# A change to a kernel

A Trainium2 kernel in raw Bass. Each change is traced through the code before it is run; then its result is given, and at the end why.

## The inputs

From the reference program:

~~~python
kernel_name = 'mk_early_fusion_d1_tok_img256_r4_0eaefa'
~~~

The reference program's inputs, by name, type and shape:

~~~text
x: float32 [16, 3, 224, 224]
txt: float32 [16, 32, 64]
L0_tok_W_embed: float32 [192, 64]
L0_tok_b_embed: float32 [64]
L0_tok_W_gcn: float32 [3, 64, 64]
L0_tok_b_gcn: float32 [3, 64]
L0_tok_W_out: float32 [64, 64]
L0_tok_b_out: float32 [64]
L0_tok_edge_index: int32 [2, 3024]
L0_attn_Wqkv: float32 [64, 192]
L0_attn_Wout: float32 [64, 64]
L0_attn_bout: float32 [64]
L0_attn_gamma: float32 [64]
L0_attn_beta: float32 [64]
L0_ffn_gate_w: float32 [64, 16]
L0_ffn_gate_b: float32 [16]
L0_ffn_w1: float32 [16, 64, 128]
L0_ffn_b1: float32 [16, 128]
L0_ffn_w2: float32 [16, 128, 64]
L0_ffn_b2: float32 [16, 64]
L0_ffn_gamma: float32 [64]
L0_ffn_beta: float32 [64]
~~~

## The kernel

This version passes the check below. Parts that the changes do not touch are left out, as marked.

~~~python
from contextlib import ExitStack
import math
import numpy as np
import concourse.bass as bass
from concourse import mybir
from concourse.alu_op_type import AluOpType as ALU
ACT = mybir.ActivationFunctionType
AX = mybir.AxisListType
F32 = mybir.dt.float32
F16 = mybir.dt.float16
BF16 = mybir.dt.bfloat16
I32 = mybir.dt.int32
GRID, PATCH, CH = 28, 8, 3
NODES = GRID * GRID
D = 64
TXT = 32
SEQ = NODES + TXT
IMAGES = 16
PAIRS = IMAGES // 2
HEADS, DH = 8, 8
TB = 112
NB = NODES // TB
TOK = SEQ // HEADS
NC = SEQ // TOK
LASTIMG = NODES - (NC - 1) * TOK
HALF = NODES // 2
RUN = PATCH // 2
KE = 2 * 2 * CH * PATCH
LAYERS = 3
EXPERTS, FF = 16, 128
GROUP = 4 * TOK
TMPS = 3
STEPS = 4 * EXPERTS
UNITS = STEPS // 2
REACH = GRID
EPS = 1e-5
SCALE = float(D) ** -0.5
TINY = 2.0 ** -60
HUGE = 3.0e38
def window(t):
    return max(0, TB * t - REACH), min(NODES, TB * (t + 1) + REACH)
LENGTH = {
    "embed": 28, "embed_copy": 12, "node_mix": 16, "node_copy": 12, "aggregate": 22, "graph_relu": 12, "tokens": 20,
    "tokens_copy": 14, "ln_center": 25, "ln_square": 12, "ln_var": 15, "ln_rstd": 28, "ln_apply": 13, "x1_turn": 10,
    "x1_copy": 13, "keys": 16, "keys_max": 11, "keys_exp": 12, "keys_turn": 12, "keys_copy": 13, "kx": 20,
    "kx_copy": 5, "kq": 5, "kq_mask": 6, "vkq": 5, "vkq_copy": 5, "heads": 20, "heads_copy": 6, "heads_turn": 10,
    "heads_turned": 13, "attn_out": 20, "attn_bias": 14, "residual": 26, "x2_split": 24, "x2_turn": 15,
    "x2_copy": 14, "logits": 15, "top2_a": 32, "top2_b": 32, "top2_exp": 5, "top2_c": 20, "gates_turn": 5,
    "gates_copy": 5, "bias2": 20, "base": 13,
}
HANDOVER = {("pe", "dve"): 8, ("pe", "act"): 8, ("dve", "pe"): 20, ("act", "pe"): 20, ("dve", "act"): 25,
            ("act", "dve"): 5, ("dve", "pool"): 5, ("pool", "dve"): 10}
def spread(steps, first, last):
    at, t = [], 0
    for k, (what, where, idx) in enumerate(steps):
        at.append(t)
        t += LENGTH[what]
        if k + 1 < len(steps):
            t += HANDOVER.get((where, steps[k + 1][1]), 0)
    return [(what, where, idx, first + a * (last - first) // at[-1]) for (what, where, idx), a in zip(steps, at)]
def graph_schedule():
    steps = [("embed", "pe", 0), ("embed", "pe", 1), ("embed_copy", "dve", 0)]
    for layer in range(LAYERS):
        steps += [("node_mix", "pe", layer), ("node_copy", "dve", layer), ("aggregate", "pe", layer),
                  ("graph_relu", "act", layer)]
    steps += [("tokens", "pe", 0), ("tokens_copy", "dve", 0)]
    return spread(steps, 0, STEPS - 2)
def attention_schedule():
    steps = [("ln_center", "dve", 0), ("ln_square", "act", 0), ("ln_var", "dve", 0), ("ln_rstd", "pool", 0),
             ("ln_apply", "dve", 0)]
    steps += [("x1_turn", "pe", 0), ("x1_copy", "act", 0), ("keys", "pe", 0), ("keys_max", "dve", 0),
              ("keys_exp", "act", 0), ("keys_turn", "pe", 0), ("keys_copy", "dve", 0), ("kx", "pe", 0),
              ("kx_copy", "dve", 0), ("kq", "pe", 0), ("kq_mask", "dve", 0), ("vkq", "pe", 0),
              ("vkq_copy", "dve", 0), ("heads", "pe", 0), ("heads_copy", "dve", 0), ("heads_copy", "act", 1),
              ("heads_turn", "pe", 0), ("heads_turned", "act", 0), ("attn_out", "pe", 0),
              ("attn_bias", "dve", 0)]
    steps += [("ln_center", "dve", 1), ("ln_square", "act", 1), ("ln_var", "dve", 1), ("ln_rstd", "pool", 1),
              ("ln_apply", "dve", 1), ("residual", "dve", 0)]
    steps += [("ln_center", "dve", 2), ("ln_square", "act", 2), ("ln_var", "dve", 2), ("ln_rstd", "pool", 2),
              ("ln_apply", "dve", 2)]
    steps += [("x2_split", "dve", 0), ("x2_turn", "pe", 0), ("x2_copy", "act", 0), ("logits", "pe", 0),
              ("top2_a", "dve", 0), ("top2_b", "dve", 0), ("top2_exp", "act", 0), ("top2_c", "dve", 0),
              ("gates_turn", "pe", 0), ("gates_copy", "dve", 0), ("bias2", "pe", 0), ("base", "dve", 0)]
    return spread(steps, 0, STEPS - 2)
def final_schedule():
    steps = []
    for b, first in ((0, STEPS // 2 + 1), (1, 1)):
        for what, where, lag in (("f_center", "dve", 0), ("f_square", "act", 3), ("f_var", "dve", 4),
                                 ("f_rstd", "pool", 5), ("f_apply", "dve", 8), ("f_gamma", "pool", 10),
                                 ("f_beta", "pool", 12), ("f_residual", "pool", 14)):
            steps.append((what, where, b, first + lag))
    return steps
def build(nc, x, txt, W_embed, b_embed, W_gcn, b_gcn, W_out, b_out, edges, Wqkv, Wout, bout, ga, ba,
          gate_w, gate_b, w1, b1, w2, b2, gf, bf, c_ident, c_iota, c_node, c_mask, c_pos, out):
    E = edges.shape[1]
    EP = 126
    EC = E // EP
    assert EP * EC == E
    with ExitStack() as ctx:
        def sb(name, shape, dt=F32):
            return ctx.enter_context(nc.sbuf_tensor(name, shape, dt))
        def sem(name):
            return ctx.enter_context(nc.semaphore(name))
        F = ctx.enter_context(nc.psum_tensor("front", [128, 4, 512], F32))
        Z = ctx.enter_context(nc.psum_tensor("hidden_ps", [128, 2, 512], F32))
        O = ctx.enter_context(nc.psum_tensor("expert_ps", [128, 2, 512], F32))
# ... lines 107 to 148 left out
        def carve(area, shape, dt=F32):
            n = int(np.prod(shape[1:])) * (4 if dt == F32 else 2) // 4
            v = area[0][0:shape[0], area[1]:area[1] + n]
            area[1] += n
            if dt != F32:
                v = v.bitcast(dt)
            names = "abcde"[:len(shape) - 1]
            return v.rearrange(f"p ({' '.join(names)}) -> p {' '.join(names)}", **dict(zip(names, shape[1:])))
        def over(shape, dt=F32):
            n = int(np.prod(shape[1:])) * (4 if dt == F32 else 2) // 4
            for area in shared:
                if area[1] + n <= area[0].shape[1]:
                    return carve(area, shape, dt)
            alone.append(sb(f"alone_{len(alone)}", shape, dt))
            return alone[-1]
# ... lines 164 to 181 left out
        X = over([TB, NB, 2 * D])
        H = over([128, NODES])
        hL = sb("hL", [TOK, NC, 2, D])
        hb = over([TOK, NC, 2, D])
        xc = over([TOK, 2 * NC, D])
        sq = over([TOK, 2 * NC, D])
        st = sb("st", [TOK, LAYERS, 5, 2 * NC])
# ... lines 189 to 193 left out
        ET = over([128, NC, TOK])
        Ek = over([TOK, NC, 128])
        kx = over([128, 128])
        kq = over([128, 128])
        vkq = over([128, 128])
        zh = Ek.rearrange("p c f -> p (c f)").rearrange("p (h t e) -> p h t e", h=2 * HEADS, t=NC)
        zT = ET
        yL = x1
        yn = over([TOK, NC, 2, D])
        x2s = over([TOK, NC, 2, 2, D], F16)
# ... lines 204 to 209 left out
        x2 = over([TOK, 2, NC, 2, D])
        hres = over([TOK, 2, NC, 2, D])
        x2T = sb("x2T", [128, 2, 2, SEQ], F16)
        gate = over([TOK, 2, 2 * NC, EXPERTS])
        base = over([TOK, 2, 2, NC, D])
# ... lines 215 to 217 left out
        ys = over([TOK, NC, D])
        fxc = over([TOK, NC, D])
        fst = sb("fst", [TOK, 5, NC])
# ... lines 221 to 250 left out
        counts = {
# ... lines 252 to 256 left out
            "zT_ready": 2, "attn_ps": 2, "attn": 2, "gam": 1, "hbeta": 1, "hres": 1, "x2_parts": 2, "x2_turned": 2, "x2T_ready": 2,
            "logits_ps": 2, "top2": 16, "top2b": 1, "top2_exp": 1, "gates": 4, "gates_turned": 1, "gates_ready": 1, "bias2_ps": 2,
            "base": 2,
            "hidden_ps": STEPS, "hidden": STEPS, "outputs_ps": UNITS, "gated": UNITS, "added": UNITS - 4,
            "folded": 4, "summed": 4, "f_stat": 6, "f_centred": 2, "f_squared": 2, "f_variance": 2, "f_rstd": 2,
            "f_normed": 2, "f_gamma": 2, "f_beta": 2, "final": 2, "stored": 32,
        }
        sems = {k: sem("s_" + k) for k in counts}
        def after(eng, name, p, k):
            v = p * counts[name] + k
            if isinstance(v, int) and v <= 0:
                return
            eng.wait_ge(sems[name], v)
        def bc(ap, n):
            return ap.unsqueeze(2).to_broadcast([ap.shape[0], ap.shape[1], n])
        def rows(ap, g):
            return ap.unsqueeze(1).to_broadcast([ap.shape[0], g, ap.shape[1]])
        def flat(ap):
            return ap.rearrange("p c b d -> p (c b) d")
        def bank16(i):
            return F[:, i, :].bitcast(F16)
        block = ctx.enter_context(nc.Block())
        @block.sync
        def _(sp):
            def row_bc(dst, src, n):
                return sp.dma_start(dst[0:TOK, :], src.partition_broadcast(TOK))
# ... lines 283 to 285 left out
            def load_images(p):
                after(sp, "embedded", p, 0)
                for sh in range(2):
                    for b in range(2):
                        src = x[bass.ds(2 * p + b, 1)].rearrange("o c (i h) w -> (o c) h i w", h=PATCH)
                        w = GRID * PATCH - RUN * sh
                        for c in range(CH):
                            r = PATCH * (CH * (2 * sh + b) + c)
                            sp.dma_start(xt[r:r + PATCH, :, 0:w], src[c, :, :, RUN * sh:]
                                         ).then_inc(sems["x_in"], 16)
# ... lines 296 to 320 left out
            def load_text(p):
                after(sp, "hbeta", p, 0)
                after(sp, "centred", p, 1 - 3)
                for b in range(2):
                    sp.dma_start(hL[LASTIMG:TOK, NC - 1, b, :], txt[bass.ds(2 * p + b, 1)].rearrange("o t d -> (o t) d")
                                 ).then_inc(sems["txt_in"], 16)
            def store(p, b):
                after(sp, "final", p, b + 1)
                sp.dma_start(out[bass.ds(2 * p + b, 1)].rearrange("o (c t) d -> (o t) c d", t=TOK), fin[:, b]
                             ).then_inc(sems["stored"], 16)
# ... lines 331 to 342 left out
            for p in range(PAIRS - 4, PAIRS):
                if p > PAIRS - 4:
                    store(p, 0)
                store(p, 1)
            sp.wait_ge(sems["stored"], 32 * PAIRS)
        def run(eng, name, front_step, ffn_step, final_step):
            graph, attention, final = graph_schedule(), attention_schedule(), final_schedule()
            def body(ahead, front, par, ffn, fpar, tail):
                for n in range(STEPS):
                    if ffn is not None:
                        ffn_step(ffn, fpar, n)
                        for what, where, b, slot in final:
                            if where == name and slot == n and b == 0:
                                final_step(what, ffn, fpar, b)
                    if tail:
                        finish(ffn - 1, 1 - fpar, n)
                    for pair, steps in ((front, attention), (ahead, graph)):
                        if pair is not None:
                            for what, where, idx, slot in steps:
                                if where == name and slot == n:
                                    front_step(what, idx, pair, par)
            def finish(p, fpar, n):
                for what, where, b, slot in final:
                    if where == name and slot == n and b == 1:
                        final_step(what, p, fpar, b)
            body(0, None, None, None, None, False)
            body(1, 0, 0, None, None, False)
            body(2, 1, 1, 0, 0, False)
            with eng.Fori(0, (PAIRS - 4) // 2) as i:
                body(2 * i + 3, 2 * i + 2, 0, 2 * i + 1, 1, True)
                body(2 * i + 4, 2 * i + 3, 1, 2 * i + 2, 0, True)
            body(PAIRS - 1, PAIRS - 2, 0, PAIRS - 3, 1, True)
            body(None, PAIRS - 1, 1, PAIRS - 2, 0, True)
            body(None, None, None, PAIRS - 1, 1, True)
            for n in range(STEPS):
                finish(PAIRS - 1, 1, n)
        NW = 2 * 11 + 7
        @block.tensor
        def _(pe):
# ... lines 382 to 411 left out
            def count(q, t, n0, n1, inc):
                if q >= 4:
                    pe.wait_ge(s_adj, inc * (q - 3))
                for j in range(EC):
                    mm(F[0:TB, q % 4, 0:n1 - n0], hot[:, 0, j, TB * t:TB * (t + 1)], hot[:, 1, j, n0:n1],
                       start=(j == 0), stop=False)
                mm(F[0:TB, q % 4, 0:n1 - n0], self_hot[:, 0, 0:TB], self_hot[:, t, n0:n1], start=False, stop=True
                   ).then_inc(s_cnt, inc)
# ... lines 420 to 524 left out
                            t.then_inc(sems["heads_turned"], 1)
# ... lines 526 to 559 left out
            def hidden(p, par, n):
                g, e = divmod(n, EXPERTS)
                if n == 0:
                    after(pe, "x2T_ready", p, 2)
                    if isinstance(p, int) and p == 0:
                        pe.wait_ge(s_w1s, 2)
                after(pe, "hidden", p, n - 1)
                for part in range(2):
                    m = mm(Z[:, n % 2, 0:GROUP], w1s[:, part, e, :],
                           x2T[:, par, g // 2, GROUP * (g % 2):GROUP * (g % 2 + 1)],
                           start=(part == 0), stop=(part == 1))
                m.then_inc(sems["hidden_ps"], 1)
            def ffn_step(p, par, n):
                if n == 0:
                    hidden(p, par, 0)
                    hidden(p, par, 1)
                if n + 2 < STEPS:
                    hidden(p, par, n + 2)
                u = n // 2
                if n % 2 == 0:
                    after(pe, "gated", p, u - 1)
                after(pe, "hidden", p, n + 1)
                for c in range(4):
                    m = mm(O[0:TOK, u % 2, 128 * c + D * (n % 2):128 * c + D * (n % 2 + 1)],
                           hid[:, n % 4, TOK * c:TOK * (c + 1)], w2s[:, n % EXPERTS, :], start=True, stop=True)
                if n % 2:
                    m.then_inc(sems["outputs_ps"], 1)
            run(pe, "pe", front_step, ffn_step, None)
        @block.scalar
        def _(act):
            act.wait_ge(s_w1p, 1)
            act.copy(w1s[:, 0].rearrange("p (h e) f -> p h (e f)", h=2), O[:].bitcast(F16)).then_inc(s_w1s, 1)
            act.wait_ge(s_w1p, 2)
            act.copy(w1s[:, 1].rearrange("p (h e) f -> p h (e f)", h=2), Z[:].bitcast(F16)).then_inc(s_w1s, 1)
            act.wait_ge(s_wcopy, 3)
            def front_step(what, idx, p, par):
                if what == "graph_relu":
                    for h in range(2):
                        after(act, "aggregated", p, 2 * idx + h + 1)
                        act.activation(H[:, HALF * h:HALF * (h + 1)], F[:, h, 0:HALF], ACT.Relu,
                                       bias=bg[:, idx:idx + 1]).then_inc(sems["graph"], 1)
                elif what == "ln_square":
                    after(act, "centred", p, idx + 1)
                    act.activation(sq[:], xc[:], ACT.Square).then_inc(sems["squared"], 1)
                elif what == "x1_copy":
                    for h in range(2):
                        after(act, "x1_turned", p, h + 1)
                        act.copy(x1T[:, 4 * h:4 * h + 4, :].rearrange("p c t -> p (c t)"), F[:, 2 + h, 0:GROUP]
                                 ).then_inc(sems["x1T_ready"], 1)
                elif what == "keys_exp":
                    after(act, "kmax", p, 1)
                    act.activation(ET[:].rearrange("p (h c) t -> p h (c t)", h=2), F[:, 2:4, 0:GROUP], ACT.Exp,
                                   bias=kneg[:], accum_out=ksum[:]).then_inc(sems["kexp"], 1)
                elif what == "heads_copy":
                    after(act, "heads_ps", p, 2)
                    act.copy(zh[:, :, 4:8, :].rearrange("p h t e -> p t h e"),
                             F[0:TOK, 3, :].rearrange("p (t h e) -> p t h e", t=4, e=DH)).then_inc(sems["heads_b"], 1)
                elif what == "heads_turned":
                    for h in range(2):
                        after(act, "heads_turned", p, h + 1)
                        act.copy(zT[:, 4 * h:4 * h + 4, :].rearrange("p c t -> p (c t)"), F[:, 2 + h, 0:GROUP]
                                 ).then_inc(sems["zT_ready"], 1)
                elif what == "x2_copy":
                    for b in range(2):
                        after(act, "x2_turned", p, b + 1)
                        act.copy(x2T[:, par, b, :], bank16(2 + b)[:, 0:SEQ]).then_inc(sems["x2T_ready"], 1)
                elif what == "top2_exp":
                    after(act, "top2", p, 10)
                    act.activation(tv[:, 5], tv[:, 4], ACT.Exp).then_inc(sems["top2_exp"], 1)
            def ffn_step(p, par, n):
                after(act, "hidden_ps", p, n + 1)
                after(act, "outputs_ps", p, n // 2 - 1)
                act.activation(hid[:, n % 4, :], Z[:, n % 2, 0:GROUP], ACT.Relu,
                               bias=b1s[:, n % EXPERTS:n % EXPERTS + 1]).then_inc(sems["hidden"], 1)
            def final_step(what, p, par, b):
                if what == "f_square":
                    after(act, "f_centred", p, b + 1)
                    after(act, "stored", p, 0)
                    act.activation(fin[:, b], fxc[:], ACT.Square).then_inc(sems["f_squared"], 1)
            run(act, "act", front_step, ffn_step, final_step)
        @block.vector
        def _(dve):
# ... lines 642 to 712 left out
            def weigh(q, t, n0, n1, inc):
                dve.wait_ge(s_cnt, inc * (q + 1))
                dve.scalar_tensor_tensor(adj[:, t, n0:n1], F[0:TB, q % 4, 0:n1 - n0], dsrc[:, t:t + 1],
                                         dinv[:, n0:n1], ALU.mult, ALU.mult).then_inc(s_adj, inc)
# ... lines 717 to 719 left out
            with dve.Else():
                for t in range(NB):
                    weigh(t, t, *window(t), 2)
            def ln_center(src, dst_c, stats, groups, p, k, pre):
                base_n = 3 * k
                dve.tensor_reduce(stats[:, 0, 0:groups], src, AX.X, ALU.add).then_inc(sems[pre + "stat"], 1)
                after(dve, pre + "stat", p, base_n + 1)
                ts(stats[:, 1, 0:groups], stats[:, 0, 0:groups], -1.0 / D, None, ALU.mult
                   ).then_inc(sems[pre + "stat"], 1)
                after(dve, pre + "stat", p, base_n + 2)
                tt(dst_c, src, bc(stats[:, 1, 0:groups], D), ALU.add).then_inc(sems[pre + "centred"], 1)
            def ln_var(sqv, stats, groups, p, k, pre):
                after(dve, pre + "squared", p, k + 1)
                dve.tensor_reduce(stats[:, 2, 0:groups], sqv, AX.X, ALU.add).then_inc(sems[pre + "stat"], 1)
                after(dve, pre + "stat", p, 3 * k + 3)
                ts(stats[:, 3, 0:groups], stats[:, 2, 0:groups], 1.0 / D, EPS, ALU.mult, ALU.add
                   ).then_inc(sems[pre + "variance"], 1)
            def front_step(what, idx, p, par):
# ... lines 738 to 745 left out
                        tt(H[:, n], F[:, h, 0:HALF], pos[:, n], ALU.add).then_inc(sems["embed"], 1)
# ... lines 747 to 753 left out
                elif what == "tokens_copy":
# ... lines 755 to 759 left out
                    tt(flat(hL[:, 0:4]), F[0:TOK, 0, :].rearrange("p (c d) -> p c d", d=D), bt, ALU.add
                       ).then_inc(sems["tokens"], 1)
                    tt(flat(hL[:, 4:7]), F[0:TOK, 1, 0:384].rearrange("p (c d) -> p c d", d=D), bt[:, 0:6], ALU.add
                       ).then_inc(sems["tokens"], 1)
                    tt(hL[0:LASTIMG, 7], F[0:LASTIMG, 1, 384:512].rearrange("p (c d) -> p c d", d=D),
                       bt[0:LASTIMG, 0:2], ALU.add).then_inc(sems["tokens"], 1)
                elif what == "ln_center":
                    if idx == 0:
                        after(dve, "tokens", p, 3)
                        src = flat(hL[:])
                    elif idx == 1:
                        after(dve, "attn", p, 2)
                        src = flat(yL[:])
                    else:
                        after(dve, "hres", p, 1)
                        src = flat(hres[:, par])
                    ln_center(src, xc[:], st[:, idx], 2 * NC, p, idx, "")
                elif what == "ln_var":
                    ln_var(sq[:], st[:, idx], 2 * NC, p, idx, "")
                elif what == "ln_apply":
# ... lines 780 to 809 left out
                elif what == "attn_bias":
                    for b in range(2):
                        after(dve, "attn_ps", p, b + 1)
                        tt(yL[:, :, b, :], F[0:TOK, 2 + b, :].rearrange("p (c d) -> p c d", d=D), rows(batt[:], NC),
                           ALU.add).then_inc(sems["attn"], 1)
                elif what == "residual":
                    after(dve, "normed", p, 2)
                    tt(flat(yn[:]), flat(yn[:]), rows(ga_b[:], 2 * NC), ALU.mult).then_inc(sems["gam"], 1)
                    after(dve, "gam", p, 1)
                    after(dve, "hbeta", p, 1)
                    after(dve, "final", p - 2, 2)
                    tt(flat(hres[:, par]), flat(yn[:]), flat(hb[:]), ALU.add).then_inc(sems["hres"], 1)
                elif what == "x2_split":
                    after(dve, "normed", p, 3)
                    v = x2[:, par]
                    cp(x2s[:, :, :, 0, :], v).then_inc(sems["x2_parts"], 1)
                    after(dve, "x2_parts", p, 1)
                    tt(x2s[:, :, :, 1, :], v, x2s[:, :, :, 0, :], ALU.subtract).then_inc(sems["x2_parts"], 1)
                elif what == "top2_a":
                    for b in range(2):
                        after(dve, "logits_ps", p, b + 1)
                        dve.tensor_reduce(lg[:, NC * b:NC * (b + 1), :],
                                          F[0:TOK, 2 + b, 0:48 * NC].rearrange("p (c u e) -> p c e u", u=3, e=EXPERTS),
                                          AX.X, ALU.add).then_inc(sems["top2"], 1)
                    after(dve, "top2", p, 2)
                    tt(lg[:], lg[:], rows(gateb[:], 2 * NC), ALU.add).then_inc(sems["top2"], 1)
                    after(dve, "top2", p, 3)
                    top(lg, 0, p, 3)
                elif what == "top2_b":
                    dve.scalar_tensor_tensor(lg2[:], ohot[:, 0], -HUGE, lg[:], ALU.mult, ALU.add
                                             ).then_inc(sems["top2"], 1)
                    after(dve, "top2", p, 8)
                    dve.tensor_reduce(tv[:, 1], lg2[:], AX.X, ALU.max).then_inc(sems["top2"], 1)
                    after(dve, "top2", p, 9)
                    tt(tv[:, 4], tv[:, 1], tv[:, 0], ALU.subtract).then_inc(sems["top2"], 1)
                    tt(hit[:, 1], lg2[:], bc(tv[:, 1], EXPERTS), ALU.is_equal).then_inc(sems["top2"], 1)
                    after(dve, "top2", p, 11)
                    tt(hit[:, 1], hit[:, 1], rows(rev[:], 2 * NC), ALU.mult).then_inc(sems["top2"], 1)
                    after(dve, "top2", p, 12)
                    dve.tensor_reduce(tv[:, 3], hit[:, 1], AX.X, ALU.max).then_inc(sems["top2"], 1)
                    after(dve, "top2", p, 13)
                    tt(ohot[:, 1], hit[:, 1], bc(tv[:, 3], EXPERTS), ALU.is_equal).then_inc(sems["top2"], 1)
                elif what == "top2_c":
                    after(dve, "top2_exp", p, 1)
                    ts(tv[:, 6], tv[:, 5], 1.0, None, ALU.add).then_inc(sems["top2"], 1)
                    after(dve, "top2", p, 15)
                    dve.reciprocal(tv[:, 7], tv[:, 6]).then_inc(sems["top2"], 1)
# ... lines 857 to 870 left out
                           ALU.add).then_inc(sems["base"], 1)
            def top(src, k, p, n0):
                dve.tensor_reduce(tv[:, k], src[:], AX.X, ALU.max).then_inc(sems["top2"], 1)
                after(dve, "top2", p, n0 + 1)
                tt(hit[:, k], src[:], bc(tv[:, k], EXPERTS), ALU.is_equal).then_inc(sems["top2"], 1)
                after(dve, "top2", p, n0 + 2)
                tt(hit[:, k], hit[:, k], rows(rev[:], 2 * NC), ALU.mult).then_inc(sems["top2"], 1)
                after(dve, "top2", p, n0 + 3)
                dve.tensor_reduce(tv[:, 2 + k], hit[:, k], AX.X, ALU.max).then_inc(sems["top2b"], 1)
                after(dve, "top2b", p, 1)
                tt(ohot[:, k], hit[:, k], bc(tv[:, 2 + k], EXPERTS), ALU.is_equal).then_inc(sems["top2"], 1)
                after(dve, "top2", p, n0 + 4)
            def ffn_step(p, par, n):
                if n % 2 == 1:
                    u = n // 2
                    g, ep = divmod(u, 8)
                    after(dve, "outputs_ps", p, u + 1)
                    gv = gate[:, par, 4 * g:4 * g + 4, 2 * ep:2 * ep + 2]
                    gv = gv.unsqueeze(3).to_broadcast([TOK, 4, 2, D])
                    src = O[0:TOK, u % 2, :].rearrange("p (c e d) -> p c e d", c=4, e=2)
                    if ep == 0:
                        after(dve, "folded", p, g - 1)
                        dst = acc[:, g % 2]
                    else:
                        after(dve, "added", p, 7 * g + ep - TMPS)
                        dst = tmp[:, (7 * g + ep) % TMPS].rearrange("p (c e d) -> p c e d", c=4, e=2)
                    tt(dst, src, gv, ALU.mult).then_inc(sems["gated"], 1)
            def final_step(what, p, par, b):
                if what == "f_center":
                    after(dve, "summed", p, 2 * b + 2)
                    ln_center(ys[:], fxc[:], fst, NC, p, b, "f_")
                elif what == "f_var":
                    ln_var(fin[:, b], fst, NC, p, b, "f_")
                elif what == "f_apply":
                    after(dve, "f_rstd", p, b + 1)
                    tt(fxc[:], fxc[:], bc(fst[:, 4, 0:NC], D), ALU.mult).then_inc(sems["f_normed"], 1)
            run(dve, "dve", front_step, ffn_step, final_step)
        @block.gpsimd
        def _(pool):
            tt = pool.tensor_tensor
            for w in (wemb, wg, wtok, wk, wq, wv, watt, b2d):
                m = pool.memset(w[:], 0.0)
            m.then_inc(s_wz, 1)
            pool.memset(one16[:], 1.0).then_inc(s_oned, 1)
            pool.memset(ones[:], 1.0).then_inc(s_oned, 1)
            pool.memset(mhalf[:], -0.5).then_inc(s_half, 1)
            for e in range(EXPERTS):
                m = pool.memset(rev[:, e:e + 1], float(EXPERTS - e))
            m.then_inc(s_half, 1)
            pool.wait_ge(s_half, 2)
            pool.wait_ge(s_deg, 1)
            tt(dsrc[:], degc[:], mhalf[0:TB, 0:NB], ALU.pow).then_inc(s_dsrc, 1)
            pool.wait_ge(s_w, 16 * NW)
            def front_step(what, idx, p, par):
                if what == "ln_rstd":
                    after(pool, "variance", p, idx + 1)
                    tt(st[:, idx, 4], st[:, idx, 3], mhalf[0:TOK, 0:2 * NC], ALU.pow).then_inc(sems["rstd"], 1)
                    if idx == 0:
                        after(pool, "hres", p, 0)
                        tt(flat(hb[:]), flat(hL[:]), rows(ba_b[:], 2 * NC), ALU.add).then_inc(sems["hbeta"], 1)
            def ffn_step(p, par, n):
                if n % 2 == 1:
                    u = n // 2
                    g, ep = divmod(u, 8)
                    if ep:
                        a = acc[:, g % 2].rearrange("p c e d -> p (c e d)")
                        after(pool, "gated", p, u + 1)
                        after(pool, "added", p, 7 * g + ep - 1)
                        tt(a, a, tmp[:, (7 * g + ep) % TMPS], ALU.add).then_inc(sems["added"], 1)
                    if ep == 7:
                        b, h = g // 2, g % 2
                        after(pool, "added", p, 7 * (g + 1))
                        if h == 0:
                            after(pool, "f_centred", p, b)
                        dst = ys[:, 4 * h:4 * h + 4, :]
                        tt(dst, acc[:, g % 2, :, 0, :], acc[:, g % 2, :, 1, :], ALU.add).then_inc(sems["folded"], 1)
                        after(pool, "folded", p, g + 1)
                        tt(dst, dst, base[:, par, b, 4 * h:4 * h + 4, :], ALU.add).then_inc(sems["summed"], 1)
            def final_step(what, p, par, b):
                if what == "f_rstd":
                    after(pool, "f_variance", p, b + 1)
                    tt(fst[:, 4, 0:NC], fst[:, 3, 0:NC], mhalf[0:TOK, 0:NC], ALU.pow).then_inc(sems["f_rstd"], 1)
                elif what == "f_gamma":
                    after(pool, "f_normed", p, b + 1)
                    tt(fxc[:], fxc[:], rows(gf_b[:], NC), ALU.mult).then_inc(sems["f_gamma"], 1)
                elif what == "f_beta":
                    after(pool, "f_gamma", p, b + 1)
                    tt(fxc[:], fxc[:], rows(bf_b[:], NC), ALU.add).then_inc(sems["f_beta"], 1)
                elif what == "f_residual":
                    after(pool, "f_beta", p, b + 1)
                    tt(fin[:, b], fxc[:], hres[:, par, :, b, :], ALU.add).then_inc(sems["final"], 1)
            run(pool, "pool", front_step, ffn_step, final_step)
# ... lines 963 to 976 left out
_INS = ["x", "txt", "L0_tok_W_embed", "L0_tok_b_embed", "L0_tok_W_gcn", "L0_tok_b_gcn", "L0_tok_W_out",
# ... lines 978 to 980 left out
def kernel(**inputs):
# ... lines 982 to 985 left out
    for name in _INS:
        a = np.ascontiguousarray(inputs[name])
        arrays["in_" + name] = a
        args.append(nc.dram_tensor("in_" + name, a.shape, mybir.dt.from_np(a.dtype), kind="ExternalInput").ap())
    for name, a in constants().items():
        arrays["const_" + name] = a
        args.append(nc.dram_tensor("const_" + name, a.shape, mybir.dt.from_np(a.dtype), kind="ExternalInput").ap())
    out = nc.dram_tensor("out_0", (IMAGES, SEQ, D), F32, kind="ExternalOutput").ap()
# ... lines 994 to 997 left out
~~~

## The check

Each version is built for the chip and then run in the instruction-level simulator with its race detector on. The run must end, and the outputs must be finite and agree with the reference within bounds. A version can fail by a data race, a semaphore race, a deadlock, NaN or inf, wrong values, a read of memory that it has not written, or a refusal by the build. The simulator fills memory that was never written with NaN and refuses most reads of bytes that still belong to an earlier tile. The race detector takes semaphore waits and drains, with what follows from them, as order. Queue order serves between TensorE's matmuls and transposes, except in the row-tile case below; on another engine it does not order a compute instruction's write after an earlier compute instruction's read, whatever the distance. It also counts as data races, when nothing orders them, two engines on one PSUM bank and 32-partition quadrant, reads included; two matmuls from different row tiles of one tiling mode into one bank and quadrant; and two Pool instructions in which different Q7 cores both read or both write the same 16 partitions, the cores being counted from each operand's start partition. A wait on an engine's compute instruction covers its earlier compute instructions. Most reads of SBUF or PSUM bytes last written under another tensor's name are refused, padding included.

## Change 1, to the kernel above

~~~diff
--- before.py
+++ after.py
@@ -40,56 +40,72 @@
 def window(t):
     return max(0, TB * t - REACH), min(NODES, TB * (t + 1) + REACH)
 LENGTH = {
-    "embed": 28, "embed_copy": 12, "node_mix": 16, "node_copy": 12, "aggregate": 22, "graph_relu": 12, "tokens": 20,
-    "tokens_copy": 14, "ln_center": 25, "ln_square": 12, "ln_var": 15, "ln_rstd": 28, "ln_apply": 13, "x1_turn": 10,
-    "x1_copy": 13, "keys": 16, "keys_max": 11, "keys_exp": 12, "keys_turn": 12, "keys_copy": 13, "kx": 20,
-    "kx_copy": 5, "kq": 5, "kq_mask": 6, "vkq": 5, "vkq_copy": 5, "heads": 20, "heads_copy": 6, "heads_turn": 10,
-    "heads_turned": 13, "attn_out": 20, "attn_bias": 14, "residual": 26, "x2_split": 24, "x2_turn": 15,
-    "x2_copy": 14, "logits": 15, "top2_a": 32, "top2_b": 32, "top2_exp": 5, "top2_c": 20, "gates_turn": 5,
-    "gates_copy": 5, "bias2": 20, "base": 13,
+    "embed": 26, "embed_copy": 11, "node_mix": 15, "node_copy": 12, "aggregate": 21, "graph_relu": 11, "tokens": 17,
+    "tokens_copy": 13, "ln_sum": 12, "ln_sub": 14, "ln_square": 10, "ln_var": 14, "ln_rstd": 29, "ln_apply": 12,
+    "hbeta": 25, "x1_turn": 8, "x1_copy": 9, "keys": 14, "keys_max": 10, "keys_exp": 10, "keys_turn": 9,
+    "keys_copy": 12, "kx": 17, "kx_copy": 3, "kq": 3, "kq_mask": 4, "vkq": 3, "vkq_copy": 3, "heads": 17,
+    "heads_copy": 6, "heads_turn": 8, "heads_turned": 9, "attn_out": 17, "attn_bias": 13, "res_gamma": 12,
+    "res_beta": 12, "x2_hi": 6, "x2_lo": 12, "x2_turn": 14, "x2_copy": 15, "logits": 10, "top2_sum": 14,
+    "top2_a": 18, "top2_b": 12, "top2_c": 13, "top2_exp": 3, "top2_d": 14, "gates_turn": 3, "gates_copy": 3,
+    "bias2": 9, "base": 13,
+    "f_sum": 6, "f_sub": 8, "f_square": 5, "f_var": 8, "f_rstd": 16, "f_apply": 6, "f_gamma": 12, "f_beta": 12,
+    "f_residual": 12,
 }
-HANDOVER = {("pe", "dve"): 8, ("pe", "act"): 8, ("dve", "pe"): 20, ("act", "pe"): 20, ("dve", "act"): 25,
-            ("act", "dve"): 5, ("dve", "pool"): 5, ("pool", "dve"): 10}
-def spread(steps, first, last):
-    at, t = [], 0
-    for k, (what, where, idx) in enumerate(steps):
-        at.append(t)
-        t += LENGTH[what]
-        if k + 1 < len(steps):
-            t += HANDOVER.get((where, steps[k + 1][1]), 0)
-    return [(what, where, idx, first + a * (last - first) // at[-1]) for (what, where, idx), a in zip(steps, at)]
-def graph_schedule():
-    steps = [("embed", "pe", 0), ("embed", "pe", 1), ("embed_copy", "dve", 0)]
+HANDOVER = {("pe", "dve"): 10, ("pe", "act"): 10, ("dve", "pe"): 20, ("act", "pe"): 20, ("dve", "act"): 25,
+            ("act", "dve"): 10, ("dve", "pool"): 10, ("pool", "dve"): 15}
+SLOT = 15.5
+SHARE = {"pe": 1.6, "dve": 1.3, "act": 1.5, "pool": 1.7}
+LAST = STEPS - 2
+def schedule():
+    graph = [("embed", "pe", 0), ("embed", "pe", 1), ("embed_copy", "dve", 0)]
     for layer in range(LAYERS):
-        steps += [("node_mix", "pe", layer), ("node_copy", "dve", layer), ("aggregate", "pe", layer),
+        graph += [("node_mix", "pe", layer), ("node_copy", "dve", layer), ("aggregate", "pe", layer),
                   ("graph_relu", "act", layer)]
-    steps += [("tokens", "pe", 0), ("tokens_copy", "dve", 0)]
-    return spread(steps, 0, STEPS - 2)
-def attention_schedule():
-    steps = [("ln_center", "dve", 0), ("ln_square", "act", 0), ("ln_var", "dve", 0), ("ln_rstd", "pool", 0),
-             ("ln_apply", "dve", 0)]
-    steps += [("x1_turn", "pe", 0), ("x1_copy", "act", 0), ("keys", "pe", 0), ("keys_max", "dve", 0),
-              ("keys_exp", "act", 0), ("keys_turn", "pe", 0), ("keys_copy", "dve", 0), ("kx", "pe", 0),
-              ("kx_copy", "dve", 0), ("kq", "pe", 0), ("kq_mask", "dve", 0), ("vkq", "pe", 0),
-              ("vkq_copy", "dve", 0), ("heads", "pe", 0), ("heads_copy", "dve", 0), ("heads_copy", "act", 1),
-              ("heads_turn", "pe", 0), ("heads_turned", "act", 0), ("attn_out", "pe", 0),
-              ("attn_bias", "dve", 0)]
-    steps += [("ln_center", "dve", 1), ("ln_square", "act", 1), ("ln_var", "dve", 1), ("ln_rstd", "pool", 1),
-              ("ln_apply", "dve", 1), ("residual", "dve", 0)]
-    steps += [("ln_center", "dve", 2), ("ln_square", "act", 2), ("ln_var", "dve", 2), ("ln_rstd", "pool", 2),
-              ("ln_apply", "dve", 2)]
-    steps += [("x2_split", "dve", 0), ("x2_turn", "pe", 0), ("x2_copy", "act", 0), ("logits", "pe", 0),
-              ("top2_a", "dve", 0), ("top2_b", "dve", 0), ("top2_exp", "act", 0), ("top2_c", "dve", 0),
-              ("gates_turn", "pe", 0), ("gates_copy", "dve", 0), ("bias2", "pe", 0), ("base", "dve", 0)]
-    return spread(steps, 0, STEPS - 2)
-def final_schedule():
-    steps = []
-    for b, first in ((0, STEPS // 2 + 1), (1, 1)):
-        for what, where, lag in (("f_center", "dve", 0), ("f_square", "act", 3), ("f_var", "dve", 4),
-                                 ("f_rstd", "pool", 5), ("f_apply", "dve", 8), ("f_gamma", "pool", 10),
-                                 ("f_beta", "pool", 12), ("f_residual", "pool", 14)):
-            steps.append((what, where, b, first + lag))
-    return steps
+    graph += [("tokens", "pe", 0), ("tokens_copy", "dve", 0)]
+    def norm(k):
+        return [("ln_sum", "dve", k), ("ln_sub", "dve", k), ("ln_square", "act", k), ("ln_var", "dve", k),
+                ("ln_rstd", "pool", k), ("ln_apply", "dve", k)]
+    attention = norm(0)
+    attention += [("x1_turn", "pe", 0), ("x1_copy", "act", 0), ("keys", "pe", 0), ("keys_max", "dve", 0),
+                  ("keys_exp", "act", 0), ("keys_turn", "pe", 0), ("keys_copy", "dve", 0), ("kx", "pe", 0),
+                  ("kx_copy", "dve", 0), ("kq", "pe", 0), ("kq_mask", "dve", 0), ("vkq", "pe", 0),
+                  ("vkq_copy", "dve", 0), ("heads", "pe", 0), ("heads_copy", "dve", 0), ("heads_copy", "act", 1),
+                  ("heads_turn", "pe", 0), ("heads_turned", "act", 0), ("attn_out", "pe", 0),
+                  ("attn_bias", "dve", 0)]
+    attention += norm(1) + [("res_gamma", "dve", 0), ("res_beta", "dve", 0)] + norm(2)
+    attention += [("x2_hi", "dve", 0), ("x2_lo", "dve", 0), ("x2_turn", "pe", 0), ("x2_copy", "act", 0),
+                  ("logits", "pe", 0), ("top2_sum", "dve", 0), ("top2_a", "dve", 0), ("top2_b", "dve", 0),
+                  ("top2_exp", "act", 0), ("top2_c", "dve", 0), ("top2_d", "dve", 0),
+                  ("gates_turn", "pe", 0), ("gates_copy", "dve", 0), ("bias2", "pe", 0), ("base", "dve", 0)]
+    def final(b):
+        return [("f_sum", "dve", b), ("f_sub", "dve", b), ("f_square", "act", b), ("f_var", "dve", b),
+                ("f_rstd", "pool", b), ("f_apply", "dve", b), ("f_gamma", "pool", b), ("f_beta", "pool", b),
+                ("f_residual", "pool", b)]
+    half = STEPS // 2
+    hbeta = [("hbeta", "pool", 0)]
+    chains = [final(1), final(0), attention, graph, hbeta]
+    begin = [1.5 * SLOT, (half + 1.5) * SLOT, 0, 0, 8 * SLOT]
+    def total(chain):
+        return sum(LENGTH[w] for w, _, _ in chain) + sum(HANDOVER.get((a[1], b[1]), 0) for a, b in zip(chain, chain[1:]))
+    even = [0, 0, 0.95 * LAST * SLOT / total(attention), 0.95 * LAST * SLOT / total(graph), 0]
+    ready, spent, at = list(begin), [0.0] * 5, [0] * 5
+    busy = dict.fromkeys(SHARE, 0.0)
+    out = [[] for _ in chains]
+    while any(at[c] < len(chains[c]) for c in range(5)):
+        start, c = min((max(ready[c], busy[chains[c][at[c]][1]], even[c] * spent[c]), c)
+                       for c in range(5) if at[c] < len(chains[c]))
+        what, where, idx = chains[c][at[c]]
+        out[c].append((what, where, idx, start))
+        at[c] += 1
+        pause = HANDOVER.get((where, chains[c][at[c]][1]), 0) if at[c] < len(chains[c]) else 0
+        ready[c] = start + LENGTH[what] + pause
+        spent[c] += LENGTH[what] + pause
+        busy[where] = start + LENGTH[what] * SHARE[where]
+    ends = max(steps[-1][3] for steps in out)
+    scale = min(1.0, LAST * SLOT / ends)
+    final1, final0, attention, graph, hbeta = [[(w, e, i, int(t * scale / SLOT)) for w, e, i, t in steps]
+                                               for steps in out]
+    return final1, final0, attention + hbeta, graph
 def build(nc, x, txt, W_embed, b_embed, W_gcn, b_gcn, W_out, b_out, edges, Wqkv, Wout, bout, ga, ba,
           gate_w, gate_b, w1, b1, w2, b2, gf, bf, c_ident, c_iota, c_node, c_mask, c_pos, out):
     E = edges.shape[1]
@@ -257,7 +273,7 @@
             "zT_ready": 2, "attn_ps": 2, "attn": 2, "gam": 1, "hbeta": 1, "hres": 1, "x2_parts": 2, "x2_turned": 2, "x2T_ready": 2,
             "logits_ps": 2, "top2": 16, "top2b": 1, "top2_exp": 1, "gates": 4, "gates_turned": 1, "gates_ready": 1, "bias2_ps": 2,
             "base": 2,
-            "hidden_ps": STEPS, "hidden": STEPS, "outputs_ps": UNITS, "gated": UNITS, "added": UNITS - 4,
+            "hidden_ps": STEPS, "hidden": STEPS, "outputs_ps": STEPS, "gated": UNITS, "added": UNITS - 4,
             "folded": 4, "summed": 4, "f_stat": 6, "f_centred": 2, "f_squared": 2, "f_variance": 2, "f_rstd": 2,
             "f_normed": 2, "f_gamma": 2, "f_beta": 2, "final": 2, "stored": 32,
         }
@@ -346,25 +362,23 @@
                 store(p, 1)
             sp.wait_ge(sems["stored"], 32 * PAIRS)
         def run(eng, name, front_step, ffn_step, final_step):
-            graph, attention, final = graph_schedule(), attention_schedule(), final_schedule()
+            final1, final0, attention, graph = schedule()
+            def put(steps, step, n, p, par):
+                for what, where, idx, slot in steps:
+                    if where == name and slot == n:
+                        step(what, idx, p, par)
             def body(ahead, front, par, ffn, fpar, tail):
                 for n in range(STEPS):
                     if ffn is not None:
                         ffn_step(ffn, fpar, n)
-                        for what, where, b, slot in final:
-                            if where == name and slot == n and b == 0:
-                                final_step(what, ffn, fpar, b)
                     if tail:
-                        finish(ffn - 1, 1 - fpar, n)
-                    for pair, steps in ((front, attention), (ahead, graph)):
-                        if pair is not None:
-                            for what, where, idx, slot in steps:
-                                if where == name and slot == n:
-                                    front_step(what, idx, pair, par)
-            def finish(p, fpar, n):
-                for what, where, b, slot in final:
-                    if where == name and slot == n and b == 1:
-                        final_step(what, p, fpar, b)
+                        put(final1, final_step, n, ffn - 1, 1 - fpar)
+                    if ffn is not None:
+                        put(final0, final_step, n, ffn, fpar)
+                    if front is not None:
+                        put(attention, front_step, n, front, par)
+                    if ahead is not None:
+                        put(graph, front_step, n, ahead, par)
             body(0, None, None, None, None, False)
             body(1, 0, 0, None, None, False)
             body(2, 1, 1, 0, 0, False)
@@ -375,7 +389,7 @@
             body(None, PAIRS - 1, 1, PAIRS - 2, 0, True)
             body(None, None, None, PAIRS - 1, 1, True)
             for n in range(STEPS):
-                finish(PAIRS - 1, 1, n)
+                put(final1, final_step, n, PAIRS - 1, 1)
         NW = 2 * 11 + 7
         @block.tensor
         def _(pe):
@@ -582,8 +596,7 @@
                 for c in range(4):
                     m = mm(O[0:TOK, u % 2, 128 * c + D * (n % 2):128 * c + D * (n % 2 + 1)],
                            hid[:, n % 4, TOK * c:TOK * (c + 1)], w2s[:, n % EXPERTS, :], start=True, stop=True)
-                if n % 2:
-                    m.then_inc(sems["outputs_ps"], 1)
+                m.then_inc(sems["outputs_ps"], 1)
             run(pe, "pe", front_step, ffn_step, None)
         @block.scalar
         def _(act):
@@ -628,10 +641,10 @@
                     act.activation(tv[:, 5], tv[:, 4], ACT.Exp).then_inc(sems["top2_exp"], 1)
             def ffn_step(p, par, n):
                 after(act, "hidden_ps", p, n + 1)
-                after(act, "outputs_ps", p, n // 2 - 1)
+                after(act, "outputs_ps", p, n - 3)
                 act.activation(hid[:, n % 4, :], Z[:, n % 2, 0:GROUP], ACT.Relu,
                                bias=b1s[:, n % EXPERTS:n % EXPERTS + 1]).then_inc(sems["hidden"], 1)
-            def final_step(what, p, par, b):
+            def final_step(what, b, p, par):
                 if what == "f_square":
                     after(act, "f_centred", p, b + 1)
                     after(act, "stored", p, 0)
@@ -720,13 +733,13 @@
             with dve.Else():
                 for t in range(NB):
                     weigh(t, t, *window(t), 2)
-            def ln_center(src, dst_c, stats, groups, p, k, pre):
-                base_n = 3 * k
+            def ln_sum(src, stats, groups, p, k, pre):
                 dve.tensor_reduce(stats[:, 0, 0:groups], src, AX.X, ALU.add).then_inc(sems[pre + "stat"], 1)
-                after(dve, pre + "stat", p, base_n + 1)
+            def ln_sub(src, dst_c, stats, groups, p, k, pre):
+                after(dve, pre + "stat", p, 3 * k + 1)
                 ts(stats[:, 1, 0:groups], stats[:, 0, 0:groups], -1.0 / D, None, ALU.mult
                    ).then_inc(sems[pre + "stat"], 1)
-                after(dve, pre + "stat", p, base_n + 2)
+                after(dve, pre + "stat", p, 3 * k + 2)
                 tt(dst_c, src, bc(stats[:, 1, 0:groups], D), ALU.add).then_inc(sems[pre + "centred"], 1)
             def ln_var(sqv, stats, groups, p, k, pre):
                 after(dve, pre + "squared", p, k + 1)
@@ -763,17 +776,13 @@
                        ).then_inc(sems["tokens"], 1)
                     tt(hL[0:LASTIMG, 7], F[0:LASTIMG, 1, 384:512].rearrange("p (c d) -> p c d", d=D),
                        bt[0:LASTIMG, 0:2], ALU.add).then_inc(sems["tokens"], 1)
-                elif what == "ln_center":
-                    if idx == 0:
-                        after(dve, "tokens", p, 3)
-                        src = flat(hL[:])
-                    elif idx == 1:
-                        after(dve, "attn", p, 2)
-                        src = flat(yL[:])
+                elif what in ("ln_sum", "ln_sub"):
+                    src = (flat(hL[:]), flat(yL[:]), flat(hres[:, par]))[idx]
+                    if what == "ln_sum":
+                        after(dve, *(("tokens", p, 3), ("attn", p, 2), ("hres", p, 1))[idx])
+                        ln_sum(src, st[:, idx], 2 * NC, p, idx, "")
                     else:
-                        after(dve, "hres", p, 1)
-                        src = flat(hres[:, par])
-                    ln_center(src, xc[:], st[:, idx], 2 * NC, p, idx, "")
+                        ln_sub(src, xc[:], st[:, idx], 2 * NC, p, idx, "")
                 elif what == "ln_var":
                     ln_var(sq[:], st[:, idx], 2 * NC, p, idx, "")
                 elif what == "ln_apply":
@@ -812,20 +821,22 @@
                         after(dve, "attn_ps", p, b + 1)
                         tt(yL[:, :, b, :], F[0:TOK, 2 + b, :].rearrange("p (c d) -> p c d", d=D), rows(batt[:], NC),
                            ALU.add).then_inc(sems["attn"], 1)
-                elif what == "residual":
+                elif what == "res_gamma":
                     after(dve, "normed", p, 2)
                     tt(flat(yn[:]), flat(yn[:]), rows(ga_b[:], 2 * NC), ALU.mult).then_inc(sems["gam"], 1)
+                elif what == "res_beta":
                     after(dve, "gam", p, 1)
                     after(dve, "hbeta", p, 1)
                     after(dve, "final", p - 2, 2)
                     tt(flat(hres[:, par]), flat(yn[:]), flat(hb[:]), ALU.add).then_inc(sems["hres"], 1)
-                elif what == "x2_split":
+                elif what == "x2_hi":
                     after(dve, "normed", p, 3)
+                    cp(x2s[:, :, :, 0, :], x2[:, par]).then_inc(sems["x2_parts"], 1)
+                elif what == "x2_lo":
                     v = x2[:, par]
-                    cp(x2s[:, :, :, 0, :], v).then_inc(sems["x2_parts"], 1)
                     after(dve, "x2_parts", p, 1)
                     tt(x2s[:, :, :, 1, :], v, x2s[:, :, :, 0, :], ALU.subtract).then_inc(sems["x2_parts"], 1)
-                elif what == "top2_a":
+                elif what == "top2_sum":
                     for b in range(2):
                         after(dve, "logits_ps", p, b + 1)
                         dve.tensor_reduce(lg[:, NC * b:NC * (b + 1), :],
@@ -833,6 +844,7 @@
                                           AX.X, ALU.add).then_inc(sems["top2"], 1)
                     after(dve, "top2", p, 2)
                     tt(lg[:], lg[:], rows(gateb[:], 2 * NC), ALU.add).then_inc(sems["top2"], 1)
+                elif what == "top2_a":
                     after(dve, "top2", p, 3)
                     top(lg, 0, p, 3)
                 elif what == "top2_b":
@@ -842,6 +854,7 @@
                     dve.tensor_reduce(tv[:, 1], lg2[:], AX.X, ALU.max).then_inc(sems["top2"], 1)
                     after(dve, "top2", p, 9)
                     tt(tv[:, 4], tv[:, 1], tv[:, 0], ALU.subtract).then_inc(sems["top2"], 1)
+                elif what == "top2_c":
                     tt(hit[:, 1], lg2[:], bc(tv[:, 1], EXPERTS), ALU.is_equal).then_inc(sems["top2"], 1)
                     after(dve, "top2", p, 11)
                     tt(hit[:, 1], hit[:, 1], rows(rev[:], 2 * NC), ALU.mult).then_inc(sems["top2"], 1)
@@ -849,7 +862,7 @@
                     dve.tensor_reduce(tv[:, 3], hit[:, 1], AX.X, ALU.max).then_inc(sems["top2"], 1)
                     after(dve, "top2", p, 13)
                     tt(ohot[:, 1], hit[:, 1], bc(tv[:, 3], EXPERTS), ALU.is_equal).then_inc(sems["top2"], 1)
-                elif what == "top2_c":
+                elif what == "top2_d":
                     after(dve, "top2_exp", p, 1)
                     ts(tv[:, 6], tv[:, 5], 1.0, None, ALU.add).then_inc(sems["top2"], 1)
                     after(dve, "top2", p, 15)
@@ -884,7 +897,7 @@
                 if n % 2 == 1:
                     u = n // 2
                     g, ep = divmod(u, 8)
-                    after(dve, "outputs_ps", p, u + 1)
+                    after(dve, "outputs_ps", p, n + 1)
                     gv = gate[:, par, 4 * g:4 * g + 4, 2 * ep:2 * ep + 2]
                     gv = gv.unsqueeze(3).to_broadcast([TOK, 4, 2, D])
                     src = O[0:TOK, u % 2, :].rearrange("p (c e d) -> p c e d", c=4, e=2)
@@ -895,10 +908,12 @@
                         after(dve, "added", p, 7 * g + ep - TMPS)
                         dst = tmp[:, (7 * g + ep) % TMPS].rearrange("p (c e d) -> p c e d", c=4, e=2)
                     tt(dst, src, gv, ALU.mult).then_inc(sems["gated"], 1)
-            def final_step(what, p, par, b):
-                if what == "f_center":
+            def final_step(what, b, p, par):
+                if what == "f_sum":
                     after(dve, "summed", p, 2 * b + 2)
-                    ln_center(ys[:], fxc[:], fst, NC, p, b, "f_")
+                    ln_sum(ys[:], fst, NC, p, b, "f_")
+                elif what == "f_sub":
+                    ln_sub(ys[:], fxc[:], fst, NC, p, b, "f_")
                 elif what == "f_var":
                     ln_var(fin[:, b], fst, NC, p, b, "f_")
                 elif what == "f_apply":
@@ -925,7 +940,9 @@
                 if what == "ln_rstd":
                     after(pool, "variance", p, idx + 1)
                     tt(st[:, idx, 4], st[:, idx, 3], mhalf[0:TOK, 0:2 * NC], ALU.pow).then_inc(sems["rstd"], 1)
+                elif what == "hbeta":
                     if idx == 0:
+                        after(pool, "tokens", p, 3)
                         after(pool, "hres", p, 0)
                         tt(flat(hb[:]), flat(hL[:]), rows(ba_b[:], 2 * NC), ALU.add).then_inc(sems["hbeta"], 1)
             def ffn_step(p, par, n):
@@ -946,7 +963,7 @@
                         tt(dst, acc[:, g % 2, :, 0, :], acc[:, g % 2, :, 1, :], ALU.add).then_inc(sems["folded"], 1)
                         after(pool, "folded", p, g + 1)
                         tt(dst, dst, base[:, par, b, 4 * h:4 * h + 4, :], ALU.add).then_inc(sems["summed"], 1)
-            def final_step(what, p, par, b):
+            def final_step(what, b, p, par):
                 if what == "f_rstd":
                     after(pool, "f_variance", p, b + 1)
                     tt(fst[:, 4, 0:NC], fst[:, 3, 0:NC], mhalf[0:TOK, 0:NC], ALU.pow).then_inc(sems["f_rstd"], 1)
~~~

### Trace

1. Hunks in order.
 - Schedules: `LENGTH`, `HANDOVER`, `SLOT`, `SHARE`, `LAST`; one `schedule()` replaces four functions, places five chains together and multiplies every start by `scale`.
 - `counts`: `outputs_ps` goes from UNITS=32 to STEPS=64 per pair.
 - `run`: `put` replaces `finish`; order in a slot is FFN, final1, final0, attention (with hbeta), graph.
 - PE `ffn_step`: increments `outputs_ps` at every n (PSUM `O`).
 - ACT: `hid` waits for n-3; `final_step` argument order.
 - DVE: `ln_center` split into sum/sub, `residual`, `x2_split` and `top2_*` split; `outputs_ps` wait n+1; `f_center` split.
 - Pool: `hbeta` becomes its own step with a `tokens` wait; `final_step` argument order.

2. Does the `outputs_ps` recount hold? PE adds 1 per step, 64 per pair, as the count says. ACT at n writes `hid[:, n % 4]`, last read by the output matmuls of step n-4, whose increment makes the value n-3. At n=0 the wait is p*64-3, for step 61 of the pair before, while slot 0 was last read at step 60: enough. At n=5 it waits for 2, the increment of step 1: exact. At n=63 it waits for 60, the increment of step 59. DVE at n=31 waits for 32, so both halves of bank u%2=1 are written. PE at even n waits for `gated` u-1, so unit u-2 has left the bank. No cycle: PE step n needs `hidden` n+1, ACT step n needs PE step n-4. The 8*64=512 total stays consistent among the printed users.

3. Is the moved `hbeta` ordered? It reads `hL` and writes `hb`. `after(pool, "tokens", p, 3)` covers the three DVE writes. The text rows come by DMA under `txt_in`; the DVE head of `tokens_copy` is left out, yet `ln_sum` 0 reads the same rows with only `tokens` as its printed wait, so any wait for the text must precede the `tokens` increments if it exists there. That part rests on unseen lines. Overwriting `hb` is guarded by `after(pool, "hres", p, 0)`. The next text DMA waits for `hbeta` p,0 and `centred`. Operands are SBUF, fp32, start partition 0, legal for Pool.

4. Do the splits lose a wait? `ln_sub` waits for `stat` 3k+1, then 3k+2. `ln_sum` keeps the old source wait, chosen by idx. `res_beta` keeps `gam`, `hbeta` and `final`. `x2_lo` keeps `x2_parts` 1. In `top2_c` the first instruction reads `tv[:, 1]` with no wait of its own, but `top2_b` on the same engine already waited for `top2` 9, the increment of that reduction. `top2_exp` waits for 10, which is the subtract in `top2_b`; `top2_d` waits for `top2_exp`. Counts still reach 16. The new argument order `(what, b, p, par)` agrees with `step(what, idx, p, par)`.

5. Now the schedule by numbers. A deadlock is possible if a consumer is issued in an engine's stream before an instruction of that same stream on which its producer depends. STEPS=64, LAST=62, SLOT=15.5, so the horizon is 62*15.5 = 961.

 Attention chain: one norm has lengths 12+14+10+14+29+12 = 91 and handovers 25+10+10+15 = 60. Three of them make 453. From `x1_turn` to `attn_bias` the lengths are 8+9+14+10+10+9+12+17+3+3+4+3+3+17+6+6+8+9+17+13 = 181. Handovers, including the one into `x1_turn`, are 20+10+20+10+25+20+10+20+10+20+10+20+10+20+10+25+20+10+20+10 = 320. The two residual steps give 24. From `x2_hi` to `base` the lengths are 6+12+14+15+10+14+18+12+3+13+14+3+3+9+13 = 159, handovers 20+10+20+10+25+10+20+10+20+10 = 155.
 Total: 453+181+320+24+159+155 = 1292.

6. What does `scale` become? The `even` factor of attention is 0.95*961/1292 = 0.71, below 1, so it never lifts a start over `ready`. But `ready[c] = start + LENGTH[what] + pause` adds up the full chain, so `base` starts no earlier than 1292-13 = 1279. Hence `ends` >= 1279 and `scale = min(1.0, LAST * SLOT / ends)` <= 961/1279 = 0.751. Contention through `busy` can only increase `ends` and lower it.

7. Which chains have a fixed anchor in the FFN loop? `begin` for final(0) is (32+1.5)*15.5 = 519.25, meant to fall after the first half. The return line applies `int(t * scale / SLOT)` to every chain, final0 included. Can contention hold `f_sum` back? Events are taken by smallest start, and ties go to the lower c; final0 is c=1, ahead of attention and graph. A DVE step chosen before it started by 519.25 and is at most 18*1.3 = 23.4 long; final1's `begin` is 23.25 and it is long finished. So `f_sum` of b=0 starts between 519.25 and about 543. Its slot is at most int(543*0.751/15.5) = 26; without contention int(519.25*0.751/15.5) = 25.

8. What does it wait for? `f_sum` has `after(dve, "summed", p, 2 * b + 2)`, with b=0: summed >= 64/16-style offset p*4 + 2. Correction of the wording: `counts["summed"]` is 4, so the target is 4p+2; for p=0 it is 2. Pool increments `summed` once per group, at ep==7: g=0 at u=7, n=15; g=1 at u=15, n=31. The second increment follows `after(pool, "gated", p, u + 1)` = gated >= 16. The sixteenth `gated` increment is DVE's own, in `ffn_step` at n=31.

9. Follow DVE in `body(2, 1, 1, 0, 0, False)`, the first body with an FFN. At n=25 it issues the unit u=12, raising `gated` to 13. Then at slot 25 or 26 `put(final0, ...)` issues `f_sum`, waiting for summed >= 2. `summed` is 1 and DVE has to pass n=31 to let it reach 2. DVE's stream cannot go beyond its wait. Pool stops on `gated`, PE stops once its `gated` wait for O is unmet, ACT follows on `hidden_ps`. Nothing else increments `summed` or `gated`. The cycle is DVE wait -> Pool -> DVE n>=27.

10. Could a wait be met from elsewhere? p=0 has no earlier pair, so no surplus count exists. The old code put this step at slot STEPS//2+1 = 33, beyond 31; the needed ratio is 480.5/519.25 = 0.925 or more, and 0.751 is far below.

11. Remaining places, briefly: final1 of pair ffn-1 begins at slot 1 and needs sums finished in the preceding body. `res_beta` waits for `final` of p-2, produced early in the same body by final1. Neither shows a fault.

12. Weighing: the `outputs_ps` recount and the moved `hbeta` close as far as printed; the scaled anchor does not. The hang arises on every schedule, at pair 0, with no data race found before it. Forecast: the run stops with DVE waiting on `summed` at slot 25 or 26 of the third body.

Verdict before the run: it deadlocks (chance of passing: 4 in 100).

### Result

The version deadlocked.

~~~text
DeadlockException: Deadlock detected!
simulate(): machine quiescent with 11 timeline(s) still parked — deadlock:
  Core 0: DVE waits for PL, PL waits for DVE.
  The program has branches, so an instruction said to be still to come may never run.
  Core 0: DVE is stuck at I-8363 (TensorReduce, kernel.py:737): s_summed (Sem186) is 1 and must be >= 2. PL I-10284 (TensorTensor, kernel.py:965) would add 1, but comes 15 instructions after I-10259, where PL is stuck; 22 more instructions would add to it.
  Core 0: PL is stuck at I-10259 (EventSemaphore, just before kernel.py:956): s_gated (Sem183) is 11 and must be >= 12. DVE I-8366 (TensorTensor, kernel.py:910) would add 1, but comes 2 instructions after I-8363, where DVE is stuck; 180 more instructions would add to it.
  Core 0: PE is stuck at I-1793 (Matmult, kernel.py:582): s_hidden (Sem181) is 26 and must be >= 27. ACT I-6333 (Activation, kernel.py:645) would add 1, but comes 2 instructions after I-6330, where ACT is stuck; 357 more instructions would add to it.
  Core 0: ACT is stuck at I-6330 (Activation, kernel.py:651): s_f_centred (Sem188) is 0 and must be >= 1. DVE I-8370 (TensorTensor, kernel.py:743) would add 1, but comes 4 instructio
~~~

## Trying a fix

Steps 6 to 9 found this. The message puts DVE's `f_sum` earlier, at slot 21 or 22: 11 `gated` increments end at n=21, Pool needs 12, and `summed` stays 1 of 2. The repair keeps final0's anchor out of `scale`; final1's shift is harmless.

~~~diff
--- before.py
+++ after.py
@@ -104,6 +104,6 @@
     ends = max(steps[-1][3] for steps in out)
     scale = min(1.0, LAST * SLOT / ends)
-    final1, final0, attention, graph, hbeta = [[(w, e, i, int(t * scale / SLOT)) for w, e, i, t in steps]
-                                               for steps in out]
+    final1, final0, attention, graph, hbeta = [[(w, e, i, int(t * (1.0 if c == 1 else scale) / SLOT))
+                                                for w, e, i, t in steps] for c, steps in enumerate(out)]
     return final1, final0, attention + hbeta, graph
 def build(nc, x, txt, W_embed, b_embed, W_gcn, b_gcn, W_out, b_out, edges, Wqkv, Wout, bout, ga, ba,
~~~

Unscaled, `f_sum` of b=0 starts at 519.25 or later, so at slot 33 or later, past n=31 where the second `summed` comes due. Its chain still ends before slot 63, and `f_sub` comes before Pool's `f_centred` wait at n=39. Slots remain monotone within each chain and the order inside a slot is common to all engines. The risk left is a fault in the moved attention or graph steps resting on left-out waits. Chance of passing: 85 in 100.

The patched version passed the check.

The run confirms that with final0 unscaled the wait for `summed` is met and no hidden second fault appears; the patched version was not run on a chip. It cures the fault by moving steps and adds no wait. The five chains are still placed together, but final0 is then turned into slots by another factor than the rest, so its steps no longer stand against the other chains as they were placed. The try's "Pool's `f_centred` wait at n=39" gives a wrong slot: the wait for this pair's first `f_centred` comes at g=2, `ep` == 7, which is u=23 and n=47, and `f_sub` comes before that too. `final(1)` is still scaled below its own anchor of 1.5 slots, harmless here because its sums belong to the preceding body.

## Why change 1 failed

An engine blocked at a wait cannot reach its own later increment, so a step that waits on the FFN loop must sit behind every instruction of its own engine on which the awaited increment depends. The rule follows from the code's in-order streams. Before the change the fixed slot `STEPS // 2 + 1` = 33 kept it. The chip would hang too (not run); the Trainium skill's page on debugging hangs lists unsatisfiable semaphore waits as a cause.

The trace in hindsight. The forecast of a deadlock was right; steps 6 to 10 decided it, and the 1292 total recounts.
Step 9, "At n=25 it issues the unit u=12, raising `gated` to 13": `gated` stops at 11, so the slot is 21 or 22. Step 7's 25 holds only without contention and its 26 is a ceiling; step 12 took the two as the value, "slot 25 or 26". Step 9's "DVE n>=27" should likewise be n=23, the next unit to raise `gated`.
Step 9, "PE stops once its `gated` wait for O is unmet, ACT follows on `hidden_ps`": ACT waits on `f_centred`, and PE on `hidden` >= 27.
Step 2, "for step 61 of the pair before": p*64-3 is reached by step 60's increment, just enough.
Step 3 leaned on left-out lines; the failing run does not settle the text rows, though the patched version passed with `hbeta` moved.

To carry over. When a generated schedule is rescaled to fit, check every step whose slot is tied to a fixed loop index: after scaling it must still come behind the iteration in which the same engine produces what it indirectly waits for.
